# A change to a kernel

A Trainium2 kernel in raw Bass. Each change is traced through the code before it is run; then its result is given, and at the end why.

## The inputs

From the reference program:

~~~python
kernel_name = 'mk_seq_preln_d2_jaxref_r8_07df1a'
~~~

The reference program's inputs, by name, type and shape:

~~~text
L0_attn_x: float32 [4, 1024, 256]
L0_attn_W_Q: float32 [256, 256]
L0_attn_W_K: float32 [256, 256]
L0_attn_W_V: float32 [256, 256]
L0_attn_W_O: float32 [256, 256]
L0_ffn_gate_w: float32 [32, 256]
L0_ffn_gate_bias: float32 [32]
L0_ffn_fc1_w: float32 [128, 256]
L0_ffn_fc2_w: float32 [256, 128]
L0_ffn_w1: float32 [32, 128, 128]
L0_ffn_w2: float32 [32, 128, 128]
L0_ffn_shared_up_w: float32 [512, 256]
L0_ffn_shared_down_w: float32 [256, 512]
L1_attn_slope_rate: float32 [16, 1, 1]
L1_attn_w_qkv: float32 [256, 6144]
L1_attn_w_gate: float32 [256, 2048]
L1_attn_w_out: float32 [2048, 256]
L1_attn_rms_weight: float32 [2048]
L1_ffn_gate_weight: float32 [128, 256]
L1_ffn_gate_up_proj: float32 [48, 192, 256]
L1_ffn_down_proj: float32 [48, 256, 96]
L1_ffn_old_to_new: int32 [128]
~~~

## The kernel

This version passes the check below. Parts that the changes do not touch are left out, as marked.

~~~python
import itertools
from contextlib import ExitStack
import concourse.bass as bass
from concourse import mybir
F32 = mybir.dt.float32
F32R = mybir.dt.float32r
BF16 = mybir.dt.bfloat16
U32 = mybir.dt.uint32
I32 = mybir.dt.int32
ALU = mybir.AluOpType
ACT = mybir.ActivationFunctionType
AX = mybir.AxisListType
# ... lines 13 to 15 left out
BATCH, SEQ = 4, 1024
# ... lines 17 to 19 left out
CHUNKS = T // CHUNK
# ... lines 21 to 73 left out
def attention_inputs_phase(nc, a, x, X, raw, q_parts, k_parts, v_rows, QR, KR, V, ident, identb, mask_q):
    R, G8 = 2 * KD, CHUNKS
    with Phase(nc, "inp") as ph:
# ... lines 77 to 161 left out
        def _(act):
            act.preload_act_table(ACT.Sqrt)
            def roots(g):
                act.wait_ge(var_ready, g + 1)
                nc.scalar.activation(std[:, cols_of(g)], std[:, cols_of(g)], ACT.Sqrt).then_inc(std_ready, 1)
            def make_rows(g):
                if g >= 2:
                    act.wait_ge(transposed, g - 1)
                act.wait_ge(scale_ready, g + 1)
                for j, t in enumerate(tiles_of(g)):
                    ins = nc.scalar.activation(rows[:, g % 2, j, :], X[:, t, :], ACT.Identity,
                                               bias=shift[:, t:t + 1], scale=rstd[:, t:t + 1])
                ins.then_inc(rows_ready, 1)
# ... lines 175 to 197 left out
            roots(0)
            make_rows(0)
            roots(1)
# ... lines 201 to 203 left out
            make_rows(1)
            act.wait_ge(v_set, 1)
            for g in range(CHUNKS):
                if g + 2 < CHUNKS:
                    roots(g + 2)
# ... lines 209 to 217 left out
                if g + 2 < CHUNKS:
                    make_rows(g + 2)
# ... lines 220 to 223 left out
        def _(dve):
            def variances(g):
                if g % (XN // TPC) == 0:
                    dve.wait_ge(x_in[g // (XN // TPC)], 16)
                for t in tiles_of(g):
                    nc.vector.bn_stats(stats[:, t, :], X[:, t, :]).then_inc(stats_ready, 1)
                dve.wait_ge(stats_ready, (g + 1) * TPC)
                for t in tiles_of(g):
                    nc.vector.bn_aggr(mv[:, t, :], stats[:, t, :]).then_inc(mv_ready, 1)
                dve.wait_ge(mv_ready, (g + 1) * TPC)
                nc.vector.tensor_scalar(std[:, cols_of(g)], mv[:, cols_of(g), 1], 1.0e-5, None, ALU.add)\
                    .then_inc(var_ready, 1)
            def scales(g):
                dve.wait_ge(std_ready, g + 1)
                nc.vector.reciprocal(rstd[:, cols_of(g)], std[:, cols_of(g)]).then_inc(rstd_ready, 1)
                dve.wait_ge(rstd_ready, g + 1)
                nc.vector.scalar_tensor_tensor(shift[:, cols_of(g)], mv[:, cols_of(g), 0], -1.0, rstd[:, cols_of(g)],
                                               ALU.mult, ALU.mult).then_inc(scale_ready, 1)
# ... lines 242 to 253 left out
            variances(0)
            scales(0)
            variances(1)
            scales(1)
# ... lines 258 to 260 left out
            variances(2)
            for g in range(CHUNKS):
                if g + 2 < CHUNKS:
                    scales(g + 2)
                if g + 1 < CHUNKS:
                    make_low(g + 1)
                for r in range(R):
                    remainder(g, r)
                    if r == 1 and g + 3 < CHUNKS:
                        variances(g + 3)
# ... lines 271 to 315 left out
def score_phase(nc, q_parts, k_parts, v_rows, max_rows, QR, KR, V, AO, ident, identb, mask_q, slope, decays, kdec,
# ... lines 317 to 360 left out
    with Phase(nc, "score") as ph:
# ... lines 362 to 558 left out
        def _(act):
            act.preload_act_table(ACT.Exp)
# ... lines 561 to 651 left out
EXPERTS, LAT, INTER, SHARED = 32, 128, 128, 512
# ... lines 653 to 656 left out
def front_phase(nc, a, AO, X, LH, LL, first_w, roots, ident, out, odd, rows):
# ... lines 658 to 662 left out
    with Phase(nc, "front") as ph:
# ... lines 664 to 732 left out
        def _(sp):
# ... lines 734 to 750 left out
            for c in range(CHUNKS):
                sp.wait_ge(act_ro, c + 1)
                sp.dma_start(roots[c], rootT[:, c % 2]).then_inc(stored[c % 2], 16)
# ... lines 754 to 887 left out
        def _(act):
# ... lines 889 to 914 left out
            def normalise(g):
                act.wait_ge(var_ready, g + 1)
                nc.scalar.activation(std[:], std[:], ACT.Sqrt).then_inc(std_ready, 1)
# ... lines 918 to 931 left out
            def square_roots(b):
                act.wait_ge(positive, b + 1)
                nc.scalar.activation(root[:], root[:], ACT.Sqrt).then_inc(rooted, 1)
# ... lines 935 to 978 left out
        def _(dve):
# ... lines 980 to 1000 left out
            def variances(g):
                if g >= 1:
                    dve.wait_ge(lines_ready, g)
                for t in range(TPC):
                    dve.wait_ge(dve_p, tile(g, t) + 1)
                    nc.vector.bn_stats(stats[:, t, :], X[:, tile(g, t), :]).then_inc(stats_ready, 1)
                for t in range(TPC):
                    dve.wait_ge(stats_ready, tile(g, t) + 1)
                    nc.vector.bn_aggr(mv[:, t, :], stats[:, t, :]).then_inc(mv_ready, 1)
                dve.wait_ge(mv_ready, tile(g, TPC))
                ts(std[:], mv[:, :, 1], 1.0e-5, None, ALU.add).then_inc(var_ready, 1)
            def scales(g):
                dve.wait_ge(std_ready, g + 1)
                nc.vector.reciprocal(rstd[:], std[:]).then_inc(rstd_ready, 1)
                dve.wait_ge(rstd_ready, g + 1)
                nc.vector.scalar_tensor_tensor(shift[:], mv[:, :, 0], -1.0, rstd[:], ALU.mult, ALU.mult)\
                    .then_inc(scale_ready, 1)
# ... lines 1018 to 1076 left out
            for i in range(CHUNKS + 1):
# ... lines 1078 to 1092 left out
                if at_a is not None:
                    add_projection(at_a)
                    variances(at_a)
# ... lines 1096 to 1101 left out
                if at_a is not None:
                    scales(at_a)
# ... lines 1104 to 1123 left out
WG = 8
def experts_phase(nc, X, LH, LL, roots, views, wraw, fc2, W1H, W1L, W2H, W2L):
# ... lines 1126 to 1131 left out
    with Phase(nc, "experts") as ph:
# ... lines 1133 to 1157 left out
        def _(sp):
            def load(g, q):
                src = roots[bass.ds(g, 1), q * QE:(q + 1) * QE, :].rearrange("o e n -> o (e n)")
# ... lines 1161 to 1351 left out
def latent_moe_layer(nc, a, X, AO, held, ident, out, odd, rows):
    with ExitStack() as c:
        LH = c.enter_context(nc.sbuf_tensor("B_LH", [P, T], F32R))
        LL = c.enter_context(nc.sbuf_tensor("B_LL", [P, T], F32R))
        wraw = c.enter_context(nc.sbuf_tensor("B_wraw", [P, 2, 2, WG, P], F32))
        fc2 = c.enter_context(nc.sbuf_tensor("B_fc2", [P, D], F32))
        roots = nc.dram_tensor("B_roots", (CHUNKS, EXPERTS, CHUNK), F32, kind="Internal").ap()
        views = (a["L0_ffn_w1"].rearrange("e l i -> l e i"), a["L0_ffn_w2"].rearrange("e i l -> i e l"))
        first = [(wraw[:, 0, w], views[w][:, 0:WG, :]) for w in range(2)]
        first += [(fc2[:], a["L0_ffn_fc2_w"])]
        front_phase(nc, a, AO, X, LH, LL, first, roots, ident, out, odd, rows)
# ... lines 1363 to 1365 left out
        experts_phase(nc, X, LH, LL, roots, views, wraw, fc2, W1H, W1L, W2H, W2L)
def linear_attention_phase(nc, X, XH, XL, ident, raw, wo_raw, dec_in, w_qkv, w_gate, w_out, rms_w, decays, kdec, bdec,
                           acc, rs, x_rows, x_first, later):
    H, DH, BLK = LH, 128, LBLK
    NBLK = SEQ // BLK
    HD = H * DH
    B4 = BATCH
    with Phase(nc, "lin") as ph:
# ... lines 1374 to 1381 left out
        o2sum = ph.sb("o2sum", [P, NBLK, B4, BLK])
# ... lines 1383 to 1424 left out
        xh = XH[:].rearrange("p k (b c l) -> p k b c l", b=B4, c=NBLK)
        xl = XL[:].rearrange("p k (b c l) -> p k b c l", b=B4, c=NBLK)
        acc_v = acc[:].rearrange("p (b c) n -> p b c n", b=B4)
        x_v = X[:].rearrange("p (b c) n -> p b c n", b=B4)
        EARLY = 2
        rows = x_first.rearrange("p (u b) n -> p u b n", b=B4)
        RUNS_OF = ((0, EARLY), (EARLY, NBLK))
# ... lines 1432 to 1435 left out
        HP, TURNS = H // 2, 2 * NBLK
        LAST = NBLK - 1
# ... lines 1438 to 1440 left out
        def after(c, j):
            return (c, 1) if j == 0 else ((c + 1) % NBLK, 0)
# ... lines 1443 to 1445 left out
        def _(sp):
# ... lines 1447 to 1458 left out
            for c in range(NBLK):
                sp.dma_start(to_rows[c], x_v[:, :, c, :]).then_inc(saved_first if c < EARLY else saved_rest, 16)
# ... lines 1461 to 1475 left out
            def head_pair(g, following):
                for c, j in itertools.product(range(NBLK), range(2)):
# ... lines 1478 to 1489 left out
            sp.wait_ge(saved_first, 16 * EARLY)
            sp.wait_ge(saved_rest, 16 * (NBLK - EARLY))
            sp.wait_ge(pe_t, KD * NBLK)
# ... lines 1493 to 1502 left out
            sp.wait_ge(k_in[0], 16 * QUADS * (HP * LAST + 2))
            sp.wait_ge(k_out[1], 16 * (HP * LAST + 1))
            sp.wait_ge(k_in[1], 16 * QUADS * (HP * LAST + 1))
        @block.gpsimd
        def _(pool):
            nc.gpsimd.memset(o2sum[:], 0.0).then_inc(sum_set, 1)
            pool.wait_ge(sum_set, 1)
            give_credit(pool, pool_qd, pool_sum)
            with pool.Fori(0, HP) as g:
                for c, j in itertools.product(range(NBLK), range(2)):
                    i = g * TURNS + 2 * c + j
                    pool.wait_ge(act_q, done(i))
                    pool.wait_ge(pe_o, done(i - 1))
                    if c == 0:
                        pool.wait_ge(dec_ready, g + 1)
                    nc.gpsimd.tensor_tensor(qd[:], qT[:, j],
                                            dec[:, j, 0:1, :].to_broadcast([P, B4, BLK]), ALU.mult).then_inc(pool_qd, 1)
                    pool.wait_ge(act_sq, done(i))
                    pool.wait_ge(pool_sum, done(i - 1))
                    nc.gpsimd.tensor_tensor(o2sum[:, c], o2sum[:, c], o2[:], ALU.add).then_inc(pool_sum, 1)
        @block.scalar
        def _(act):
            act.preload_act_table(ACT.Sqrt)
            give_credit(act, act_q, act_k, act_v, act_g, act_sq, act_goh)
            def roots(run):
                cols = slice(RUNS_OF[run][0] * B4, RUNS_OF[run][1] * B4)
                act.wait_ge(var_ready, run + 1)
                nc.scalar.activation(std[:, cols], std[:, cols], ACT.Sqrt).then_inc(std_ready, 1)
            def make_rows(c):
                act.wait_ge(scale_ready, 1 if c < EARLY else 2)
                if c >= 2:
                    act.wait_ge(pe_t, KD * (c - 1))
                for b in range(B4):
                    t = c * B4 + b
                    ins = nc.scalar.activation(rows[:, c % 2, b], x_v[:, b, c, :], ACT.Identity, bias=shift[:, t:t + 1],
                                               scale=rstd[:, t:t + 1])
                ins.then_inc(rows_ready, 1)
            def high(c, k):
                act.wait_ge(pe_t, KD * c + k + 1)
                nc.scalar.activation(xh[:, k, :, c, :], turned_rows(c, k), ACT.Copy).then_inc(act_xh, 1)
            def weights_high(load):
                act.wait_ge(w_in, (load + 1) * 64)
                act.wait_ge(pe_g, done(load * TURNS - 1))
                act.wait_ge(pe_v, done(load * TURNS - 1))
                for pair in PARTS:
                    nc.scalar.activation(WH[:, pair], raw[:, pair], ACT.Copy).then_inc(wh_ready, 1)
            def queries(n, u):
                act.wait_ge(pe_out1, done(n - 2))
                act.wait_ge(pool_qd, done(n - 2))
                act.wait_ge(pe_q, done(n))
                nc.scalar.activation(qT[:, u], PJ[:, 0], ACT.Silu).then_inc(act_q, 1)
            def keys(n, u):
                act.wait_ge(pe_k, done(n))
                nc.scalar.activation(kT[:, u], PJ[:, 1], ACT.Silu).then_inc(act_k, 1)
            def qk(n, u):
                queries(n, u)
                keys(n, u)
            def values(m, slot, half):
                act.wait_ge(pe_v, done(m))
                nc.scalar.activation(v[:, slot, 2 * half:2 * half + 2, :], VP[:], ACT.Silu).then_inc(act_v, 1)
            def gates(n, u):
                act.wait_ge(dve_go, done(n - 2))
                act.wait_ge(pe_g, done(n))
                nc.scalar.activation(gT[:, u], PJ[:, 0], ACT.Tanh, scale=0.5).then_inc(act_g, 1)
            def square(i):
                act.wait_ge(dve_go, done(i))
                act.wait_ge(pool_sum, done(i - 1))
                nc.scalar.activation(o2[:], O[:], ACT.Square).then_inc(act_sq, 1)
            def gated_high(i):
                act.wait_ge(pe_out1, done(i - 1))
                act.wait_ge(dve_go, done(i))
                nc.scalar.activation(goh[:], go[:], ACT.Copy).then_inc(act_goh, 1)
            roots(0)
            make_rows(0)
            weights_high(0)
            act.preload_act_table(ACT.Silu)
            for k in range(KD):
                high(0, k)
            make_rows(1)
            qk(0, 0)
# ... lines 1583 to 1602 stand in the diff
                        queries(i + 1, 1)
                        gated_high(i)
                        keys(i + 1, 1)
                        square(i)
                        gates(i + 1, 1)
                    elif c < LAST:
                        qk(i + 1, 1 - j)
                        gated_high(i)
                        square(i)
                        values(g * TURNS + 2 * (c + 1) + j, (c + 1) % 2, j)
                        gates(i + 1, 1 - j)
                    else:
                        weights_high(g + 1)
                        gated_high(i)
                        square(i)
                        qk(i + 1, 0)
# ... lines 1619 to 1624 stand in the diff
            act.wait_ge(mean_ready, 1)
            nc.scalar.activation(rs[:], rs[:], ACT.Sqrt).then_inc(root_ready, 1)
        @block.tensor
        def _(pe):
            give_credit(pe, pe_q, pe_k, pe_v, pe_g, pe_s, pe_o, pe_kv, pe_out0, pe_out1)
            def project(bank, w, c, j, sem):
                n = 0
                for a, x in ((WH, xh), (WH, xl), (WL, xh)):
                    for k in range(KD):
                        ins = nc.tensor.matmul(PJ[:, bank], a[:, w, k, j * DH:(j + 1) * DH], x[:, k, :, c, :],
                                               start=(n == 0), stop=(n == 3 * KD - 1))
                        n += 1
                ins.then_inc(sem, 1)
            def project_q(n, c, j, load):
                if (c, j) == (0, 0):
                    pe.wait_ge(wl_ready, 2 * load + 1)
                pe.wait_ge(act_g, done(n - 1))
                project(0, Q, c, j, pe_q)
            def project_k(n, c, j):
                pe.wait_ge(act_k, done(n - 1))
                project(1, K, c, j, pe_k)
            def project_qk(n, c, j, load):
                project_q(n, c, j, load)
                project_k(n, c, j)
            def project_g(n, c, j):
                pe.wait_ge(act_q, done(n))
                project(0, G, c, j, pe_g)
            def project_v(m, c, half, load):
                if c == 0:
                    pe.wait_ge(wl_ready, 2 * load + 2)
                pe.wait_ge(act_v, done(m - 1))
                for b in range(2):
                    n = 0
                    for x, a in ((xh, WH), (xl, WH), (xh, WL)):
                        for k in range(KD):
                            ins = nc.tensor.matmul(VP[:, b, :], x[:, k, 2 * half + b, c, :], a[:, V, k, :],
                                                   start=(n == 0), stop=(n == 3 * KD - 1))
                            n += 1
                ins.then_inc(pe_v, 1)
            def output(i, g, j):
                pe.wait_ge(dve_gol, done(i))
                pe.wait_ge(wo_ready, 2 * g + j + 1)
                for half in range(2):
                    pe.wait_ge(dve_acc[half], done(i - 1))
                    for b in range(2):
                        for n, (x, w) in enumerate(((goh, WOH), (goh, WOL), (gol, WOH))):
                            ins = nc.tensor.matmul(OUT[:, half, b, :], x[:, 2 * half + b, :], w[:, j],
                                                   start=(n == 0), stop=(n == 2))
                    ins.then_inc(pe_out[half], 1)
            def turn_rows(c, k):
                pe.wait_ge(rows_ready, c + 1)
                if c:
                    pe.wait_ge(dve_sd, done(2 * (c - 1)))
                    pe.wait_ge(dve_xl, KD * c + k)
                to = turned_rows(c, k)
                for b in range(B4):
                    ins = nc.tensor.transpose(to[:, b, :], rows[:, c % 2, b, k * P:(k + 1) * P], ident[:])
                ins.then_inc(pe_t, 1)
            for k in range(KD):
                turn_rows(0, k)
            pe.wait_ge(dve_xl, KD)
            project_qk(0, 0, 0, 0)
            project_v(0, 0, 0, 0)
            project_g(0, 0, 0)
            project_v(1, 0, 1, 0)
            def head_pair(g, first):
                for c, j in itertools.product(range(NBLK), range(2)):
                    i = g * TURNS + 2 * c + j
                    turning = first and j == 0 and c < LAST
                    if first and j == 1 and c < LAST:
                        pe.wait_ge(dve_xl, KD * (c + 2))
                    pe.wait_ge(act_k, done(i))
                    pe.wait_ge(dve_sd, done(i - 1))
                    for b in range(B4):
                        ins = nc.tensor.matmul(S[:, b, :], kT[:, j, b, :], qT[:, j, b, :], start=True, stop=True)
                    ins.then_inc(pe_s, 1)
                    if c < LAST:
                        project_qk(i + 1, c + j, 1 - j, g)
                        if turning:
                            turn_rows(c + 1, 0)
# ... lines 1705 to 1710 left out
                    pe.wait_ge(act_v, done(g * TURNS + 2 * c + 1))
                    pe.wait_ge(dve_sd, done(i))
                    pe.wait_ge(pool_qd, done(i))
                    pe.wait_ge(act_sq, done(i - 1))
                    for b in range(B4):
                        ins = nc.tensor.matmul(O[:, b, :], v[:, c % 2, b, j * DH:(j + 1) * DH], sd[:, b, :],
                                               start=True, stop=(c == 0))
                        if c:
                            ins = nc.tensor.matmul(O[:, b, :], kv[:, j, b, :], qd[:, b, :], start=False, stop=True)
                    ins.then_inc(pe_o, 1)
                    if c < LAST:
                        if (c, j) != (0, 0):
                            pe.wait_ge(dve_kv, g * STATES + 2 * c + j)
                        pe.wait_ge(dve_kd, done(g * STATES + 2 * c + j))
                        for b in range(B4):
                            ins = nc.tensor.matmul(KT[:, b, :], kd[:, b, :], v[:, c % 2, b, j * DH:(j + 1) * DH],
                                                   start=True, stop=True)
                        ins.then_inc(pe_kv, 1)
                        if turning:
                            turn_rows(c + 1, 1)
                            project_g(i + 1, c, 1)
                            output(i, g, 0)
                            pe.wait_ge(dve_xl, KD * (c + 2))
                            project_v(g * TURNS + 2 * (c + 1), c + 1, 0, g)
                        else:
                            project_v(g * TURNS + 2 * (c + 1) + j, c + 1, j, g)
                            project_g(i + 1, c + j, 1 - j)
                            output(i, g, j)
                    elif j == 0:
                        project_k(i + 1, c, 1)
                        project_g(i + 1, c, 1)
                    else:
                        project_qk(i + 1, 0, 0, g + 1)
                        project_v(i + 1, 0, 0, g + 1)
                        output(i, g, j)
                        project_g(i + 1, 0, 0)
                        project_v(i + 2, 0, 1, g + 1)
            head_pair(0, True)
            with pe.Fori(1, HP) as g:
                head_pair(g, False)
            pe.wait_ge(memsets, 1)
            pe.wait_ge(pool_sum, done(H * NBLK - 1))
            pe.wait_ge(act_v, done(H * NBLK + 1))
            VS = VP[:].rearrange("p b l -> p (b l)")
            for b in range(B4):
                for c in range(NBLK):
                    t = b * NBLK + c
                    ins = nc.tensor.matmul(VS[:, t:t + 1], o2sum[:, c, b, :], ones[:, 0:1], start=True, stop=True)
            ins.then_inc(pe_sum, 1)
        @block.vector
        def _(dve):
            nc.vector.memset(ones[:], 1.0).then_inc(memsets, 1)
            dve.wait_ge(rms_in, 16)
            give_credit(dve, dve_sd, dve_kd, dve_go, dve_gol, dve_acc0, dve_acc1)
            def weights_low(load, part):
                dve.wait_ge(wh_ready, 2 * load + part + 1)
                pair = PARTS[part]
                nc.vector.tensor_tensor(WL[:, pair], raw[:, pair], WH[:, pair].bitcast(F32), ALU.subtract)\
                    .then_inc(wl_ready, 1)
            def weights_out(load, heads):
                dve.wait_ge(wo_in, (load + 1) * 16)
                for j in range(2):
                    n = 2 * load + j + 1
                    nc.vector.tensor_scalar(WO[:, j], wo_raw[:, j], rms[:, heads[j]], 0.5, ALU.mult, ALU.mult)\
                        .then_inc(wo_scaled, 1)
                    dve.wait_ge(wo_scaled, n)
                    nc.vector.tensor_scalar(WOH[:, j], WO[:, j], 1.0, None, ALU.mult).then_inc(woh_ready, 1)
                    dve.wait_ge(woh_ready, n)
                    nc.vector.tensor_tensor(WOL[:, j], WO[:, j], WOH[:, j].bitcast(F32), ALU.subtract)\
                        .then_inc(wo_ready, 1)
            def add_output(i, c, new=False):
                if new:
                    dve.wait_ge(saved_first, 16 * EARLY)
                    if c >= EARLY:
                        dve.wait_ge(saved_rest, 16 * (NBLK - EARLY))
                for half in range(2):
                    dve.wait_ge(pe_out[half], done(i))
                    dve.wait_ge(dve_acc[half], done(i - 1))
                    dst = acc_v[:, 2 * half:2 * half + 2, c, :]
                    if new:
# ... lines 1791 to 1801 stand in the diff
                cols = slice(blocks[0] * B4, (blocks[-1] + 1) * B4)
                dve.wait_ge(mv_ready, cols.stop)
                nc.vector.tensor_scalar(std[:, cols], mv[:, cols, 1], 1.0e-5, None, ALU.add).then_inc(var_ready, 1)
            def scales(run):
                cols = slice(RUNS_OF[run][0] * B4, RUNS_OF[run][1] * B4)
                dve.wait_ge(std_ready, run + 1)
                nc.vector.reciprocal(rstd[:, cols], std[:, cols]).then_inc(rstd_ready, 1)
                dve.wait_ge(rstd_ready, run + 1)
                nc.vector.scalar_tensor_tensor(shift[:, cols], mv[:, cols, 0], -1.0, rstd[:, cols], ALU.mult, ALU.mult)\
                    .then_inc(scale_ready, 1)
            def low(c, k):
                dve.wait_ge(act_xh, KD * c + k + 1)
                nc.vector.tensor_tensor(xl[:, k, :, c, :], turned_rows(c, k), xh[:, k, :, c, :].bitcast(F32), ALU.subtract)\
                    .then_inc(dve_xl, 1)
            def key_blocks(i, g, c, j):
                dve.wait_ge(k_out[j], 16 * (g * LAST + c + 1))
# ... lines 1818 to 1833 stand in the diff
                    i, h = g * TURNS + 2 * c + j, g * 2 + j
                    turning = first and j == 0 and c < LAST
                    if (c, j) == (0, 0):
                        dve.wait_ge(pool_qd, done(i - 1))
                        dve.wait_ge(dve_sd, done(i - 1))
                        dve.wait_ge(dec_loaded, (g + 1) * 16)
                        nc.vector.tensor_scalar(dec[:], dec_in[:], 1.0, None, ALU.mult).then_inc(dec_ready, 1)
                        dve.wait_ge(dec_ready, g + 1)
                    dve.wait_ge(pe_s, done(i))
                    dve.wait_ge(pe_o, done(i - 1))
                    nc.vector.tensor_tensor(sd[:], S[:], dec[:, j, 1:2, :].to_broadcast([P, B4, BLK]),
                                            ALU.mult).then_inc(dve_sd, 1)
                    if c < LAST:
                        dve.wait_ge(k_in[j], 16 * QUADS * (g * LAST + c + 2))
                        if (c, j) != (0, 0):
                            dve.wait_ge(pe_kv, done(g * STATES + 2 * c + j - 1))
                        nc.vector.tensor_scalar(kd[:], krow[:, j], kdec[:, bass.ds(h, 1)], None, ALU.mult)\
                            .then_inc(dve_kd, 1)
# ... lines 1852 to 1859 stand in the diff
                    dve.wait_ge(pe_o, done(i))
                    dve.wait_ge(act_g, done(i))
                    dve.wait_ge(dve_gol, done(i - 1))
                    nc.vector.scalar_tensor_tensor(go[:], gT[:, j], 1.0, O[:], ALU.add, ALU.mult)\
                        .then_inc(dve_go, 1)
                    if c < LAST:
                        dve.wait_ge(pe_kv, done(g * STATES + 2 * c + j))
                        if c == 0:
                            nc.vector.tensor_copy(kv[:, j], KT[:]).then_inc(dve_kv, 1)
                        else:
                            dve.wait_ge(dve_kv, g * STATES + 2 * (c - 1) + j + 1)
                            nc.vector.scalar_tensor_tensor(kv[:, j], kv[:, j], bdec[:, bass.ds(h, 1)], KT[:],
                                                           ALU.mult, ALU.add).then_inc(dve_kv, 1)
                    if (c, j) == (LAST, 1):
                        add_output(i - 1, c, new=first)
                    if turning:
                        low(c + 1, 1)
                    dve.wait_ge(act_goh, done(i))
                    dve.wait_ge(pe_out1, done(i - 1))
                    nc.vector.tensor_tensor(gol[:], go[:], goh[:].bitcast(F32), ALU.subtract).then_inc(dve_gol, 1)
                    if (c, j) == (LAST, 1):
# ... lines 1881 to 1886 stand in the diff
            with dve.Fori(1, HP) as g:
                head_pair(g, False)
            dve.wait_ge(pe_sum, 1)
            nc.vector.tensor_scalar(rs[:], VP[:].rearrange("p b l -> p (b l)")[:, 0:TILES], 1.0 / HD, 1.0e-6,
                                    ALU.mult, ALU.add).then_inc(mean_ready, 1)
            dve.wait_ge(root_ready, 1)
            nc.vector.reciprocal(rs[:], rs[:])
def linear_attention_layer(nc, a, X, ident, decays, kdec, bdec, acc, rs, gate, o2n, x_rows, x_first):
    with ExitStack() as c:
        XH = c.enter_context(nc.sbuf_tensor("C_XH", [P, KD, T], F32R))
        XL = c.enter_context(nc.sbuf_tensor("C_XL", [P, KD, T], F32R))
        raw = c.enter_context(nc.sbuf_tensor("C_w", [P, 4, KD, 2 * P], F32))
        wo_raw = c.enter_context(nc.sbuf_tensor("C_w_out", [P, 2, D], F32))
        dec_in = c.enter_context(nc.sbuf_tensor("C_dec", [P, 2, 2, LBLK], F32))
        w_qkv, w_gate, w_out = a["L1_attn_w_qkv"], a["L1_attn_w_gate"], a["L1_attn_w_out"]
        later = [(gate[:], a["L1_ffn_gate_weight"].rearrange("(k p) n -> p k n", p=P)),
                 (o2n[:], a["L1_ffn_old_to_new"].rearrange("(p o) -> p o", o=1))]
        linear_attention_phase(nc, X, XH, XL, ident, raw, wo_raw, dec_in, w_qkv, w_gate, w_out,
                               a["L1_attn_rms_weight"], decays, kdec, bdec, acc, rs, x_rows, x_first, later)
KEPT, OLD, WIDTH, CAP, TOP_D = 48, 128, 96, 96, 8
BLANKS = (T + 96) // 96
ROW = D + KEPT
SLOTS = 8
JOINS = 4
def ranking_phase(nc, raw, o2n, x_rows, x_first, acc, rs, ident, rows, out, idx):
    HI, LO = CAP // 8, 8
    EG = KEPT // 8
    COLS = TPC * KEPT
    ROUND = 1.5 * 2 ** 23
    TAKEN = -3.0e38
    with Phase(nc, "rank") as ph:
        x_rest = ph.sb("x_rest", [P, TILES - RT, D])
        stats = ph.sb("stats", [P, TILES, 6])
        mv = ph.sb("mv", [P, TILES, 2])
        std = ph.sb("std", [P, TILES])
        rstd = ph.sb("rstd", [P, TILES])
        shift = ph.sb("shift", [P, TILES])
        lines = ph.sb("lines", [P, 2, TPC, D])
        XH = ph.sb("XH", [P, 2, KD, CHUNK], F32R)
        XL = ph.sb("XL", [P, 2, KD, CHUNK], F32R)
        cols_i = ph.sb("cols_i", [P, KEPT], I32)
        cols = ph.sb("cols", [P, KEPT])
        known = ph.sb("known", [P, 1])
        perm = ph.sb("perm", [P, KEPT])
        GT = ph.sb("GT", [P, KD, P])
        GH = ph.sb("GH", [P, KD, KEPT], F32R)
        GL = ph.sb("GL", [P, KD, KEPT], F32R)
        ones = ph.sb("ones", [P, P])
        absent = ph.sb("absent", [KEPT, 1])
        pen = ph.sb("pen", [KEPT, 1])
        lt = ph.sb("lt", [KEPT, CHUNK])
        eighths = ph.sb("eighths", [P, P], BF16)
        below = ph.sb("below", [P, P], BF16)
        place_i = ph.sb("place_i", [P, 1], I32)
        place = ph.sb("place", [P, 1])
        spare_i = ph.sb("spare_i", [CAP, 1], I32)
        spare = ph.sb("spare", [CAP, 1])
        step_i = ph.sb("step_i", [P, 1, HI, 8], I32)
        step_no = ph.sb("step_no", [P, 1, HI, 8], BF16)
        same_lo = ph.sb("same_lo", [CAP, 8])
        same_hi = ph.sb("same_hi", [CAP, HI])
        top = ph.sb("top", [P, TILES, 8])
        ntop = ph.sb("ntop", [P, TILES])
        left = ph.sb("left", [P, TPC, KEPT])
        sel = ph.sb("sel", [P, 2, TPC, KEPT], BF16)
        ex = ph.sb("ex", [P, 2, TPC, KEPT])
        es = ph.sb("es", [P, 3, TPC, KEPT])
        total = ph.sb("total", [P, 2, TPC, 1])
        w = ph.sb("w", [P, TILES, KEPT])
        tally = ph.sb("tally", [P, 3, KEPT], BF16)
        before = ph.sb("before", [P, 2, KEPT], BF16)
        u = ph.sb("u", [P, 2, COLS])
        t2 = ph.sb("t2", [P, COLS])
        hi = ph.sb("hi", [P, 2, COLS], BF16)
        lo = ph.sb("lo", [P, 2, COLS], BF16)
        A = ph.sb("A", [P, 3, TPC * EG, HI, 8], BF16)
        B = ph.sb("B", [P, 2, LO, COLS], BF16)
        BB = ph.sb("BB", [P, 3, 2 * LO, COLS], BF16)
        picked = ph.sb("picked", [CAP, EG * 2 * LO, 8])
        parts = ph.sb("parts", [CAP, EG, 2, LO])
# ... lines 1967 to 1991 left out
        def run_of(g):
            return [r for r, (first, _) in enumerate(VARY) if first == g]
# ... lines 1994 to 2162 left out
        def _(act):
            act.wait_ge(pe_gt, 1)
            nc.scalar.activation(GT[:].rearrange("p k n -> p (k n)"), tr[:, 0, 0:KD * P], ACT.Copy).then_inc(act_gt, 1)
            def roots(run):
                part = slice(VARY[run][0] * TPC, VARY[run][1] * TPC)
                act.wait_ge(var_ready, run + 1)
                nc.scalar.activation(std[:, part], std[:, part], ACT.Sqrt).then_inc(std_ready, 1)
            def make_lines(g):
                for run in run_of(g):
                    act.wait_ge(scale_ready, run + 1)
# ... lines 2173 to 2180 left out
            roots(0)
# ... lines 2182 to 2184 left out
            for i in range(STEPS):
                for run in run_of(i + 1):
                    roots(run)
# ... lines 2188 to 2227 left out
        def _(dve):
            tt, ts = nc.vector.tensor_tensor, nc.vector.tensor_scalar
            def statistics(g):
# ... lines 2231 to 2243 left out
                for run, (first, end) in enumerate(VARY):
                    if g + 1 == end:
                        dve.wait_ge(mv_ready, end * TPC)
                        part = slice(first * TPC, end * TPC)
                        ts(std[:, part], mv[:, part, 1], 1.0e-5, None, ALU.add).then_inc(var_ready, 1)
            def scales(run):
                part = slice(VARY[run][0] * TPC, VARY[run][1] * TPC)
                dve.wait_ge(std_ready, run + 1)
                nc.vector.reciprocal(rstd[:, part], std[:, part]).then_inc(rstd_ready, 1)
                dve.wait_ge(rstd_ready, run + 1)
                nc.vector.scalar_tensor_tensor(shift[:, part], mv[:, part, 0], -1.0, rstd[:, part],
                                               ALU.mult, ALU.mult).then_inc(scale_ready, 1)
# ... lines 2256 to 2264 left out
            scales(0)
# ... lines 2266 to 2286 left out
            for i in range(STEPS):
                for run in run_of(i + 1):
                    scales(run)
# ... lines 2290 to 2366 left out
def kept_experts_phase(nc, a, rows, out, odd, idx, ident):
# ... lines 2368 to 2370 left out
    with Phase(nc, "kept") as ph:
# ... lines 2372 to 2386 left out
        sums = (out, odd)
# ... lines 2388 to 2400 left out
        def _(pool):
# ... lines 2402 to 2406 left out
            def scatter(e):
                pool.wait_ge(dve_y, done(e))
                nc.gpsimd.indirect_dma_start(out=sums[e % 2],
# ... lines 2410 to 2475 left out
        def _(act):
            act.preload_act_table(ACT.Silu)
            give_credit(act, act_x, act_g)
            with act.Fori(0, KEPT // S) as i:
                for u in range(S):
# ... lines 2481 to 2487 left out
                    nc.scalar.activation(sg[:, b], GP[:, b, 0:CAP], ACT.Silu).then_inc(act_g, 1)
# ... lines 2489 to 2505 left out
def build_program(nc, a, out):
    x = a["L0_attn_x"].rearrange("b s d -> (b s) d")
    with ExitStack() as ctx:
# ... lines 2509 to 2517 left out
        odd = nc.dram_tensor("odd_sums", (T + SPARE, D), F32, kind="Internal").ap()
# ... lines 2519 to 2552 left out
~~~

## The check

Each version is built for the chip and then run in the instruction-level simulator with its race detector on. The run must end, and the outputs must be finite and agree with the reference within bounds. A version can fail by a data race, a semaphore race, a deadlock, NaN or inf, wrong values, a read of memory that it has not written, or a refusal by the build. The simulator fills memory that was never written with NaN and refuses most reads of bytes that still belong to an earlier tile.

## Change 1, to the kernel above

~~~diff
--- before.py
+++ after.py
@@ -1583,20 +1583,19 @@
             values(0, 0, 0)
             gates(0, 0)
             values(1, 0, 1)
-            act.preload_act_table(ACT.Sqrt)
-            roots(1)
-            act.preload_act_table(ACT.Silu)
             def head_pair(g, first):
                 for c, j in itertools.product(range(NBLK), range(2)):
                     i = g * TURNS + 2 * c + j
                     if first and j == 0 and c < LAST:
+                        if c == 1:
+                            make_rows(2)
                         qk(i + 1, 1)
                         high(c + 1, 0)
                         gated_high(i)
                         square(i)
                         high(c + 1, 1)
                         gates(i + 1, 1)
-                        if c + 2 < NBLK:
+                        if 1 <= c < NBLK - 2:
                             make_rows(c + 2)
                         values(g * TURNS + 2 * (c + 1), (c + 1) % 2, 0)
                     elif (c, j) == (LAST, 0):
@@ -1619,6 +1618,10 @@
                         values(i + 1, 0, 0)
                         gates(i + 1, 0)
                         values(i + 2, 0, 1)
+                    if first and (c, j) == (0, 1):
+                        act.preload_act_table(ACT.Sqrt)
+                        roots(1)
+                        act.preload_act_table(ACT.Silu)
             head_pair(0, True)
             with act.Fori(1, HP) as g:
                 head_pair(g, False)
@@ -1791,11 +1794,12 @@
                         nc.vector.tensor_copy(dst, OUT[:, half]).then_inc(dve_acc[half], 1)
                     else:
                         nc.vector.tensor_tensor(dst, OUT[:, half], dst, ALU.add).then_inc(dve_acc[half], 1)
-            def variances(run):
-                blocks = range(*RUNS_OF[run])
+            def sums(blocks):
                 for c in blocks:
                     for b in range(B4):
                         nc.vector.bn_stats(stats[:, c * B4 + b, :], x_v[:, b, c, :]).then_inc(stats_ready, 1)
+            def variances(run):
+                blocks = range(*RUNS_OF[run])
                 dve.wait_ge(stats_ready, B4 * (blocks[-1] + 1))
                 for t in range(blocks[0] * B4, (blocks[-1] + 1) * B4):
                     nc.vector.bn_aggr(mv[:, t, :], stats[:, t, :]).then_inc(mv_ready, 1)
@@ -1818,16 +1822,15 @@
                 dve.wait_ge(act_k, done(i))
                 nc.vector.transpose(kblk[:, j].rearrange("p b l -> p (b l)"), kT[:, j].rearrange("p b l -> p (b l)"))\
                     .then_inc(dve_kblk, 1)
+            sums(range(EARLY))
             variances(0)
             scales(0)
             weights_low(0, 0)
             for k in range(KD):
                 low(0, k)
             weights_low(0, 1)
+            key_blocks(0, 0, 0, 0)
             weights_out(0, (slice(0, 1), slice(1, 2)))
-            variances(1)
-            key_blocks(0, 0, 0, 0)
-            scales(1)
             dve.wait_ge(memsets, 1)
             def head_pair(g, first):
                 for c, j in itertools.product(range(NBLK), range(2)):
@@ -1852,8 +1855,14 @@
                     c1, j1 = after(c, j)
                     if c1 < LAST and (c, j) != (LAST, 1):
                         key_blocks(i + 1, g, c1, j1)
+                    if first and (c, j) == (1, 0):
+                        scales(1)
                     if turning:
                         low(c + 1, 0)
+                    if first and (c, j) == (0, 0):
+                        sums((2,))
+                    if first and (c, j) == (0, 1):
+                        sums((5,))
                     if (c, j) == (LAST, 1):
                         weights_low(g + 1, 0)
                         weights_low(g + 1, 1)
@@ -1881,6 +1890,10 @@
                         key_blocks(i + 1, g + 1, 0, 0)
                     if (c, j) != (LAST, 0):
                         add_output(i, c, new=first and j == 0)
+                    if first and c == 0:
+                        sums(range(3, 5) if j == 0 else range(6, 8))
+                        if j:
+                            variances(1)
                     if (c, j) == (LAST, 1):
                         weights_out(g + 1, [bass.ds((h + 1 + k) % H, 1) for k in range(2)])
             head_pair(0, True)
~~~

### Trace

1. The diff, hunk by hunk.
 - ACT prologue: the Sqrt table load, `roots(1)` (std, var_ready, std_ready) and the Silu load leave the prologue. In head_pair, `make_rows(2)` (rows slot 0, scale_ready, pe_t, rows_ready) moves to the head of turn (1,0), and the tail call is limited to `1 <= c < NBLK - 2`.
 - ACT end of turn (0,1): the table loads and `roots(1)` return here.
 - DVE `variances` is split: `sums(blocks)` issues bn_stats (stats, stats_ready), and `variances` keeps the bn_aggr part (mv, mv_ready, std, var_ready).
 - DVE prologue: `sums(range(EARLY))` is added, `key_blocks(0,0,0,0)` moves before `weights_out`, and `variances(1)` and `scales(1)` leave.
 - DVE head_pair: `scales(1)` goes after the `key_blocks` of turn (1,0), `sums((2,))` into (0,0) and `sums((5,))` into (0,1).
 - DVE turn end: `sums(3..4)` at the end of (0,0), `sums(6..7)` and `variances(1)` at the end of (0,1).

2. Which blocks go through `make_rows`, and is any lost? The constants fit NBLK = 8 (sums reach block 7), EARLY = 2, LAST = 7. The old tail call ran for c = 0..5 and made blocks 2..7. The new tail runs for c = 1..5 and makes 3..7, and block 2 comes from the head of (1,0). All blocks appear once, in ascending order, so `rows_ready` still counts block c as c + 1. PE `turn_rows(2, ...)` occurs in PE turn (1,0) and waits for `rows_ready` 3.

3. Statistics counts. `sums(range(2))` gives stats_ready 8 and `variances(0)` waits for 4 * 2 = 8. Later sums arrive in the order 2, then 3 and 4, then 5, then 6 and 7, giving 12, 20, 24, 32. `variances(1)` waits for 4 * 8 = 32 after all of them, and everything is on the DVE queue. The wait for the full total covers every block, so in `variances(1)` stats is read only after every stats write. This place closes.

4. Could `add_output` overwrite X before the late bn_stats? `add_output` waits on `saved_first` before its first write, which suggests that acc may share storage with X. In turns (0,0) and (0,1) it writes only block c = 0 through `acc_v[:, ..., c, :]`. The late sums read blocks 2 to 7. Block 0 was measured in the prologue, and `variances(0)` waited for those counts. No overlap.

5. Can `roots(1)` at the end of ACT turn (0,1) be reached and served? It waits for `var_ready` 2, from `variances(1)` at the end of DVE turn (0,1), i = 1. Before that, DVE needs `pe_out[half]` done(1) in `add_output(1, 0)`. PE issues `output(1, 0, 1)` after `project_v(3, ...)` and `project_g(2, 1, 0)`. The latter waits for `act_q` done(2), given by `qk(2, 0)` in ACT turn (0,1), ahead of `roots(1)`. `project_v(3)` needs `act_v` done(2), which is `values(2, ...)` in ACT turn (0,0). The `gol` step needs `act_goh` done(1), and that `gated_high(1)` is also ahead of `roots(1)`. DVE therefore reaches `variances(1)`, and ACT receives `var_ready` 2. The std columns go DVE, then ACT, with var_ready and std_ready between them.

6. Next, ACT turn (1,0), i = 2. Order of issue: `make_rows(2)` first, then `qk(i + 1, 1)` = `qk(3, 1)`. `make_rows(2)` contains `act.wait_ge(scale_ready, 1 if c < EARLY else 2)`. With c = 2 the wait is for 2. `scale_ready` is raised once per `scales` call: `scales(0)` in the prologue makes 1, `scales(1)` makes 2. Thus ACT stands still until DVE has run `scales(1)`.

7. DVE turn (1,0), i = 2. It waits for `pe_s` done(2) and `pe_o` done(1), writes sd, waits for `k_in` and `pe_kv`, writes kd, and then runs `c1, j1 = after(c, j)`. `after(1, 0)` returns (1, 1). The test `c1 < LAST and (c, j) != (LAST, 1)` is 1 < 7 and true, so `key_blocks(3, 0, 1, 1)` is issued. Only after it stands the new `if first and (c, j) == (1, 0): scales(1)`.

8. What does that `key_blocks` wait for? Its lines are `dve.wait_ge(k_out[j], ...)` and `dve.wait_ge(act_k, done(i))`, with i = 3, so `act_k` at done(3). The increments of act_k come from `keys`: `keys(0)` in the prologue, `keys(1)` in turn (0,0), `keys(2)` in (0,1) through `qk(i + 1, 1 - j)`, `keys(3)` in (1,0) through `qk(3, 1)`.

9. The definition of `done` and of the credits is left out. Could done(3) already be met by `keys(2)`? PE waits `act_k, done(i)` before the matmul that reads `kT[:, j]` of turn i, and `project_k(n)` waits for done(n - 1) before overwriting `PJ[:, 1]`. Those two uses only make sense if done(n) means that the keys of turn n are written. So done(3) needs `keys(3)` itself.

10. The circle: DVE waits in `key_blocks(3, 0, 1, 1)` for `keys(3)`. `keys(3)` stands on the ACT queue behind `make_rows(2)`. `make_rows(2)` waits for `scale_ready` 2, from `scales(1)`, which stands on the DVE queue behind that `key_blocks`. The Trainium skill's PSUM page states that the ScalarE and VectorE queues are strict FIFO, so neither engine can pass its blocked wait.

11. Can another engine break it? `scale_ready` gets increments only from `scales` among the printed lines, and it is in no printed `give_credit` list. `act_k` is raised by `keys` and by ACT's own credit, which done() already counts. PE `project_k(3)` can finish, but only ACT can drain it. No table load or DMA enters the circle.

12. Remaining places. The moved `key_blocks(0,0,0,0)` waits for `act_k` done(0) from `qk(0, 0)` in the ACT prologue, whose projections need xl and WL, both ahead of it on DVE; the ACT path there has no wait on `weights_out`. That closes. The operands are the old ones, so the build has nothing new to refuse. Row writes for blocks 3..7 keep the `pe_t` wait.

13. Weighing: the statistics split, the roots move and the `key_blocks` move close. The circle in turn (1,0) does not depend on timing: every schedule meets it in the first head pair, before any later fault could show. The forecast is that ACT and DVE wait on each other for ever.

Verdict before the run: it deadlocks (chance of passing: 3 in 100).

### Result

The version deadlocked.

~~~text
DeadlockException: Deadlock detected!
simulate(): machine quiescent with 9 timeline(s) still parked — deadlock:
  Core 0: ACT waits for DVE, DVE waits for ACT.
  The program has branches, so an instruction said to be still to come may never run.
  Core 0: ACT is stuck at I-15405 (EventSemaphore, just before kernel.py:1537): lin_scale_ready (Sem145) is 1 and must be >= 2. DVE I-18871 (TensorScalarPtr, kernel.py:1814) would add 1, but comes 2 instructions after I-18867, where DVE is stuck.
  Core 0: DVE is stuck at I-18867 (StreamTranspose, kernel.py:1823): lin_act_k (Sem126) is 7 and must be >= 8. ACT I-15415 (Activation, kernel.py:1556) would add 1, but comes 7 instructions after I-15405, where ACT is stuck; 29 more instructions would add to it.
  Core 0: PL is stuck at I-15210 (EventSemaphore, just before kernel.py:1522): lin_act_sq (Sem129) is 6 and must be >= 7. ACT I-15423 (Activation, kernel.py:1570) would add 1, but comes 12 instructions after I-15405, where ACT is stuck; 29 more instructions would add to it.
  Core 0: SP is stuck at I-14751 (DMACopy, kernel.py:1469): lin_dve_kblk (Sem153) is 3 and must be >= 4. DVE I-18867 (StreamTranspose, kernel.py:1823) would add 1, but DVE is stuck at it; 25 more instructions would add to it.
  Core 0: PE is stuck at I-16292 (EventSemaphore, just before kernel.p
~~~

## Trying a fix

Step 10 found this fault: ACT at `lin_scale_ready` 1 of 2 is `make_rows(2)`, and DVE at `lin_act_k` 7 of 8 is `key_blocks(3, 0, 1, 1)`. The PL, SP and PE lines follow from that circle; the PE line is cut.

~~~diff
--- before.py
+++ after.py
@@ -1854,8 +1854,8 @@
                             .then_inc(dve_kd, 1)
                     c1, j1 = after(c, j)
+                    if first and (c, j) == (1, 0):
+                        scales(1)
                     if c1 < LAST and (c, j) != (LAST, 1):
                         key_blocks(i + 1, g, c1, j1)
-                    if first and (c, j) == (1, 0):
-                        scales(1)
                     if turning:
                         low(c + 1, 0)
~~~

With `scales(1)` ahead of `key_blocks`, DVE needs only `std_ready` 2, which ACT's `roots(1)` gives before `make_rows(2)`. ACT then reaches `keys(3, 1)` and `key_blocks` can proceed. No count or buffer changes. The remaining risk is a second fault hidden behind turn (1,0); the `rows_ready` waits in `turn_rows` still order row reads of X before later `add_output` writes, so passing is likely. Chance of passing: 91 in 100.

The patched version passed the check.

The run confirms that the swap breaks the circle, and the check found no second fault behind it; on a chip the patched version was not run. The patch is a cure and keeps every move of the change. `key_blocks(3, 0, 1, 1)` now stands behind the wait for `std_ready` 2, which `roots(1)` raises ahead of `keys(3)` on the ACT queue, so that wait makes no new circle. The cause counts the PE line among those that "follow from that circle", but the text shown names no semaphore for PE, so that part is inferred.

## Why change 1 failed

The rule is that two in-order queues must not each hold the increment that the other waits for behind their own wait for the other's increment. It comes from the code's waits together with the strict FIFO that the Trainium skill states for ScalarE and VectorE.

Before the change `scales(1)` stood in the DVE prologue, ahead of every `key_blocks` call inside `head_pair`, and `roots(1)` in the ACT prologue, so `make_rows(2)` never waited on work behind it. A chip would hang on the same circle (not run).

The trace in hindsight. Steps 6 to 10 decided it, and they hold. Step 9 rested on the left-out definition of `done`, and step 11 on printed lines alone for the sources of `scale_ready`; the message bears both out, and the patched version's pass fits them. Step 2 inferred NBLK = 8 from the sums, which the pass does not contradict. Step 4 only surmised that acc shares storage with X, a doubt that neither run settles.

To carry over. When a call that raises a count, or one that waits for it, is moved on an in-order queue, check which waits stand ahead of the raising call, and whether any of them needs, directly or through further engines, something queued behind the wait for that count.
